# Double-buffered gathers, reordered layer-1 tiles and interleaved head layers in the CIN tower kernel

A Trainium2 kernel in raw Bass, reviewed for correctness before it was run.

## The reference

~~~python
import numpy as np
import jax
import jax.numpy as jnp
def _softmax(x, axis=-1):
    return jax.nn.softmax(x, axis=axis)
def _gelu(x):
    return jax.nn.gelu(x, approximate=True)
def _silu(x):
    return jax.nn.silu(x)
def _sigmoid(x):
    return jax.nn.sigmoid(x)
def _layernorm(x, axis=-1, eps=1e-05):
    m = jnp.mean(x, axis=axis, keepdims=True)
    v = jnp.var(x, axis=axis, keepdims=True)
    return (x - m) / jnp.sqrt(v + eps)
def _scatter_add(tgt, idx, src, axis=0):
    return tgt.at[idx].add(src)
def _segment_sum(src, seg, n):
    return jax.ops.segment_sum(src, seg, n)
kernel_name = 'mk_dlrm_tower_d1_rec_r8_109c0c'
def setup_inputs(seed: int=0):
    np.random.seed(seed)
    _w = jnp.asarray
    def _rec_inputs():
        import jax
        import jax.numpy as jnp
        _tk = jax.random.key(seed)
        dense_ctx = jax.random.normal(jax.random.fold_in(_tk, 190), (512, 16), jnp.float32)
        ids = jnp.stack([jax.random.randint(jax.random.fold_in(_tk, 200 + f), (512,), 0, v, jnp.int32) for f, v in enumerate([125000, 1250, 1250, 1000, 1250, 1000, 125000, 1000, 125000, 1000, 1000, 1000, 1250, 1250, 1250, 1250, 12500, 12500, 1000, 1000, 1250, 1250, 12500, 12500, 1250, 12500, 1250, 1000, 1250, 1000, 1000, 1000])], axis=1)
        tbl_0 = 0.05 * jax.random.normal(jax.random.fold_in(_tk, 500 + 0), (125000, 64), jnp.float32)
        tbl_1 = 0.05 * jax.random.normal(jax.random.fold_in(_tk, 500 + 1), (1250, 64), jnp.float32)
        tbl_2 = 0.05 * jax.random.normal(jax.random.fold_in(_tk, 500 + 2), (1250, 64), jnp.float32)
        tbl_3 = 0.05 * jax.random.normal(jax.random.fold_in(_tk, 500 + 3), (1000, 64), jnp.float32)
        tbl_4 = 0.05 * jax.random.normal(jax.random.fold_in(_tk, 500 + 4), (1250, 64), jnp.float32)
        tbl_5 = 0.05 * jax.random.normal(jax.random.fold_in(_tk, 500 + 5), (1000, 64), jnp.float32)
        tbl_6 = 0.05 * jax.random.normal(jax.random.fold_in(_tk, 500 + 6), (125000, 64), jnp.float32)
        tbl_7 = 0.05 * jax.random.normal(jax.random.fold_in(_tk, 500 + 7), (1000, 64), jnp.float32)
        tbl_8 = 0.05 * jax.random.normal(jax.random.fold_in(_tk, 500 + 8), (125000, 64), jnp.float32)
        tbl_9 = 0.05 * jax.random.normal(jax.random.fold_in(_tk, 500 + 9), (1000, 64), jnp.float32)
        tbl_10 = 0.05 * jax.random.normal(jax.random.fold_in(_tk, 500 + 10), (1000, 64), jnp.float32)
        tbl_11 = 0.05 * jax.random.normal(jax.random.fold_in(_tk, 500 + 11), (1000, 64), jnp.float32)
        tbl_12 = 0.05 * jax.random.normal(jax.random.fold_in(_tk, 500 + 12), (1250, 64), jnp.float32)
        tbl_13 = 0.05 * jax.random.normal(jax.random.fold_in(_tk, 500 + 13), (1250, 64), jnp.float32)
        tbl_14 = 0.05 * jax.random.normal(jax.random.fold_in(_tk, 500 + 14), (1250, 64), jnp.float32)
        tbl_15 = 0.05 * jax.random.normal(jax.random.fold_in(_tk, 500 + 15), (1250, 64), jnp.float32)
        tbl_16 = 0.05 * jax.random.normal(jax.random.fold_in(_tk, 500 + 16), (12500, 64), jnp.float32)
        tbl_17 = 0.05 * jax.random.normal(jax.random.fold_in(_tk, 500 + 17), (12500, 64), jnp.float32)
        tbl_18 = 0.05 * jax.random.normal(jax.random.fold_in(_tk, 500 + 18), (1000, 64), jnp.float32)
        tbl_19 = 0.05 * jax.random.normal(jax.random.fold_in(_tk, 500 + 19), (1000, 64), jnp.float32)
        tbl_20 = 0.05 * jax.random.normal(jax.random.fold_in(_tk, 500 + 20), (1250, 64), jnp.float32)
        tbl_21 = 0.05 * jax.random.normal(jax.random.fold_in(_tk, 500 + 21), (1250, 64), jnp.float32)
        tbl_22 = 0.05 * jax.random.normal(jax.random.fold_in(_tk, 500 + 22), (12500, 64), jnp.float32)
        tbl_23 = 0.05 * jax.random.normal(jax.random.fold_in(_tk, 500 + 23), (12500, 64), jnp.float32)
        tbl_24 = 0.05 * jax.random.normal(jax.random.fold_in(_tk, 500 + 24), (1250, 64), jnp.float32)
        tbl_25 = 0.05 * jax.random.normal(jax.random.fold_in(_tk, 500 + 25), (12500, 64), jnp.float32)
        tbl_26 = 0.05 * jax.random.normal(jax.random.fold_in(_tk, 500 + 26), (1250, 64), jnp.float32)
        tbl_27 = 0.05 * jax.random.normal(jax.random.fold_in(_tk, 500 + 27), (1000, 64), jnp.float32)
        tbl_28 = 0.05 * jax.random.normal(jax.random.fold_in(_tk, 500 + 28), (1250, 64), jnp.float32)
        tbl_29 = 0.05 * jax.random.normal(jax.random.fold_in(_tk, 500 + 29), (1000, 64), jnp.float32)
        tbl_30 = 0.05 * jax.random.normal(jax.random.fold_in(_tk, 500 + 30), (1000, 64), jnp.float32)
        tbl_31 = 0.05 * jax.random.normal(jax.random.fold_in(_tk, 500 + 31), (1000, 64), jnp.float32)
        _rk = jax.random.fold_in(_tk, 7)
        W_top1 = 0.0693375 * jax.random.normal(jax.random.fold_in(_tk, 801), (208, 512), jnp.float32)
        W_top2 = 0.0441942 * jax.random.normal(jax.random.fold_in(_tk, 802), (512, 256), jnp.float32)
        W_top3 = 0.0625 * jax.random.normal(jax.random.fold_in(_tk, 803), (256, 1), jnp.float32)
        b_top1 = jnp.zeros((512,), jnp.float32)
        b_top2 = jnp.zeros((256,), jnp.float32)
        return (dense_ctx, ids, tbl_0, tbl_1, tbl_2, tbl_3, tbl_4, tbl_5, tbl_6, tbl_7, tbl_8, tbl_9, tbl_10, tbl_11, tbl_12, tbl_13, tbl_14, tbl_15, tbl_16, tbl_17, tbl_18, tbl_19, tbl_20, tbl_21, tbl_22, tbl_23, tbl_24, tbl_25, tbl_26, tbl_27, tbl_28, tbl_29, tbl_30, tbl_31, W_top1, b_top1, W_top2, b_top2, W_top3)
    dense_ctx, ids, tbl_0, tbl_1, tbl_2, tbl_3, tbl_4, tbl_5, tbl_6, tbl_7, tbl_8, tbl_9, tbl_10, tbl_11, tbl_12, tbl_13, tbl_14, tbl_15, tbl_16, tbl_17, tbl_18, tbl_19, tbl_20, tbl_21, tbl_22, tbl_23, tbl_24, tbl_25, tbl_26, tbl_27, tbl_28, tbl_29, tbl_30, tbl_31, W_top1, b_top1, W_top2, b_top2, W_top3 = _rec_inputs()
    def _L0_rec_setup():
        import jax, jax.numpy as jnp
        import numpy as np
        F0 = 32
        D = 64
        B = 256
        def _cin_layer(h, h0, W, b):
            Hn = h.shape[1]
            Mn = h0.shape[1]
            Wr = W.reshape(W.shape[0], Hn, Mn)
            x = jnp.einsum('bhd,bmd,ohm->bod', h, h0, Wr) + b[None, :, None]
            return jax.nn.relu(x)
        key = jax.random.key(seed)
        k1, k2, k3 = jax.random.split(key, 3)
        inputs = jax.random.normal(k1, (B, F0, D), dtype=jnp.float32)
        W1 = jax.random.normal(k2, (128, F0 * F0), dtype=jnp.float32) * (1.0 / np.sqrt(F0 * F0))
        b1 = jnp.zeros((128,), dtype=jnp.float32)
        W2 = jax.random.normal(k3, (128, 64 * F0), dtype=jnp.float32) * (1.0 / np.sqrt(64 * F0))
        b2 = jnp.zeros((128,), dtype=jnp.float32)
        return {'inputs': inputs, 'W1': W1, 'b1': b1, 'W2': W2, 'b2': b2}
    _L0_rec_all = _L0_rec_setup()
    _L0_rec_in = {k: v for k, v in _L0_rec_all.items() if k in ('W1', 'b1', 'W2', 'b2')}
    del _L0_rec_all
    return {'dense_ctx': dense_ctx, 'ids': ids, 'tbl_0': tbl_0, 'tbl_1': tbl_1, 'tbl_2': tbl_2, 'tbl_3': tbl_3, 'tbl_4': tbl_4, 'tbl_5': tbl_5, 'tbl_6': tbl_6, 'tbl_7': tbl_7, 'tbl_8': tbl_8, 'tbl_9': tbl_9, 'tbl_10': tbl_10, 'tbl_11': tbl_11, 'tbl_12': tbl_12, 'tbl_13': tbl_13, 'tbl_14': tbl_14, 'tbl_15': tbl_15, 'tbl_16': tbl_16, 'tbl_17': tbl_17, 'tbl_18': tbl_18, 'tbl_19': tbl_19, 'tbl_20': tbl_20, 'tbl_21': tbl_21, 'tbl_22': tbl_22, 'tbl_23': tbl_23, 'tbl_24': tbl_24, 'tbl_25': tbl_25, 'tbl_26': tbl_26, 'tbl_27': tbl_27, 'tbl_28': tbl_28, 'tbl_29': tbl_29, 'tbl_30': tbl_30, 'tbl_31': tbl_31, 'W_top1': W_top1, 'b_top1': b_top1, 'W_top2': W_top2, 'b_top2': b_top2, 'W_top3': W_top3, 'L0_rec_W1': _L0_rec_in['W1'], 'L0_rec_b1': _L0_rec_in['b1'], 'L0_rec_W2': _L0_rec_in['W2'], 'L0_rec_b2': _L0_rec_in['b2']}
def reference(dense_ctx, ids, tbl_0, tbl_1, tbl_2, tbl_3, tbl_4, tbl_5, tbl_6, tbl_7, tbl_8, tbl_9, tbl_10, tbl_11, tbl_12, tbl_13, tbl_14, tbl_15, tbl_16, tbl_17, tbl_18, tbl_19, tbl_20, tbl_21, tbl_22, tbl_23, tbl_24, tbl_25, tbl_26, tbl_27, tbl_28, tbl_29, tbl_30, tbl_31, W_top1, b_top1, W_top2, b_top2, W_top3, L0_rec_W1, L0_rec_b1, L0_rec_W2, L0_rec_b2):
    import jax
    import jax.numpy as jnp
    def _L0_rec_ref(inputs, W1, b1, W2, b2):
        import jax, jax.numpy as jnp
        import numpy as np
        F0 = 32
        D = 64
        B = 256
        def _cin_layer(h, h0, W, b):
            Hn = h.shape[1]
            Mn = h0.shape[1]
            Wr = W.reshape(W.shape[0], Hn, Mn)
            x = jnp.einsum('bhd,bmd,ohm->bod', h, h0, Wr) + b[None, :, None]
            return jax.nn.relu(x)
        h0 = inputs
        x1 = _cin_layer(h0, h0, W1, b1)
        next_hidden = x1[:, :64]
        direct1 = x1[:, 64:]
        direct2 = _cin_layer(next_hidden, h0, W2, b2)
        result = jnp.concatenate([direct1, direct2], axis=1)
        return jnp.sum(result, axis=-1)
    e = jnp.stack([tbl_0[ids[:, 0]], tbl_1[ids[:, 1]], tbl_2[ids[:, 2]], tbl_3[ids[:, 3]], tbl_4[ids[:, 4]], tbl_5[ids[:, 5]], tbl_6[ids[:, 6]], tbl_7[ids[:, 7]], tbl_8[ids[:, 8]], tbl_9[ids[:, 9]], tbl_10[ids[:, 10]], tbl_11[ids[:, 11]], tbl_12[ids[:, 12]], tbl_13[ids[:, 13]], tbl_14[ids[:, 14]], tbl_15[ids[:, 15]], tbl_16[ids[:, 16]], tbl_17[ids[:, 17]], tbl_18[ids[:, 18]], tbl_19[ids[:, 19]], tbl_20[ids[:, 20]], tbl_21[ids[:, 21]], tbl_22[ids[:, 22]], tbl_23[ids[:, 23]], tbl_24[ids[:, 24]], tbl_25[ids[:, 25]], tbl_26[ids[:, 26]], tbl_27[ids[:, 27]], tbl_28[ids[:, 28]], tbl_29[ids[:, 29]], tbl_30[ids[:, 30]], tbl_31[ids[:, 31]]], axis=1)
    z = _L0_rec_ref(e, L0_rec_W1, L0_rec_b1, L0_rec_W2, L0_rec_b2)
    z = z.reshape(z.shape[0], -1)
    h = jnp.concatenate([z, dense_ctx], axis=1)
    h = jnp.maximum(h @ W_top1 + b_top1, 0.0)
    h = jnp.maximum(h @ W_top2 + b_top2, 0.0)
    y = h @ W_top3
    return y
_drawn_inputs = setup_inputs
def setup_inputs(seed=0):
    import zlib
    import numpy as np
    out = dict(_drawn_inputs(seed))
    spreads = {'b_top1': (0.0, 2.0),
     'b_top2': (0.0, 2.0),
     'L0_rec_b1': (0.0, 0.325),
     'L0_rec_b2': (0.0, 0.718)}
    factors = {'tbl_0': 8.0,
     'tbl_1': 8.0,
     'tbl_2': 8.0,
     'tbl_3': 8.0,
     'tbl_4': 8.0,
     'tbl_5': 8.0,
     'tbl_6': 8.0,
     'tbl_7': 8.0,
     'tbl_8': 8.0,
     'tbl_9': 8.0,
     'tbl_10': 8.0,
     'tbl_11': 8.0,
     'tbl_12': 8.0,
     'tbl_13': 8.0,
     'tbl_14': 8.0,
     'tbl_15': 8.0,
     'tbl_16': 8.0,
     'tbl_17': 8.0,
     'tbl_18': 8.0,
     'tbl_19': 8.0,
     'tbl_20': 8.0,
     'tbl_21': 8.0,
     'tbl_22': 8.0,
     'tbl_23': 8.0,
     'tbl_24': 8.0,
     'tbl_25': 8.0,
     'tbl_26': 8.0,
     'tbl_27': 8.0,
     'tbl_28': 8.0,
     'tbl_29': 8.0,
     'tbl_30': 8.0,
     'tbl_31': 8.0,
     'L0_rec_W1': 8.0,
     'L0_rec_W2': 8.0,
     'dense_ctx': 8.0}
    for name, (base, spread) in spreads.items():
        noise = np.random.default_rng([zlib.crc32(name.encode()), seed]).standard_normal(out[name].shape)
        drawn = base * np.exp(spread * noise) if base else spread * noise
        out[name] = jnp.asarray(drawn.astype(out[name].dtype))
    for name, factor in factors.items():
        out[name] = (out[name] * factor).astype(out[name].dtype)
    return out
~~~

## The kernel before

This version passed the check below.

~~~python
from contextlib import ExitStack
import concourse.bass as bass
from concourse import mybir
ALU = mybir.AluOpType
ACT = mybir.ActivationFunctionType
F32 = mybir.dt.float32
F32R = mybir.dt.float32r
I32 = mybir.dt.int32
P = 128
BANK = 512
B, F, D = 512, 32, 64
NC = 2
N = NC * BANK
UB = N // D
U = B // UB
Q = P // F
NG = UB // Q
T1 = 4
A_ARR, B_ARR = 4, 4
HG, MG = 64 // A_ARR, F // B_ARR
T2 = A_ARR * B_ARR
L1T = 1 + T1
PER = L1T + T2
RING = 8
SPLIT = (2, 5, 7, 10, 12, 14)
HRING = 3
HI = 1 + len(SPLIT)
CTX = 16
N1, N2 = 512, 256
HEAD_PARTS = (slice(0, B - UB), slice(B - UB, B))
HEAD_LOADS = 6
def build(nc, ids, offs, table, w1a, w1b, w1x, b1, w2, b2, wt1z1, wt1z2, bt1, wt2, bt2, wt3, ctxT, out):
    rows = nc.dram_tensor("rows", (U, 2 * F, N), F32, kind="Internal").ap()
    def fields(offset, dims):
        return bass.AP(rows.tensor, offset * N, [[2 * F * N, U]] + [[s * N, n] for s, n in dims] + [[1, N]])
    rep_src = fields(0, [(0, Q), (1, F)])
    roll_src = [fields(4 * t, [(1, Q), (1, F)]) for t in range(T1)]
    far_src = fields(F // 2, [(0, 3), (1, F)])
    b_src = [fields(MG * j, [(0, HG), (1, MG)]) for j in range(B_ARR)]
    store_dst = [bass.AP(rows.tensor, copy * F * N, [[2 * F * N, U], [NG * D, Q], [N, F], [1, NG * D]]) for copy in range(2)]
    ctx = ExitStack()
    with ctx:
        def sb(name, shape, dt=F32):
            return ctx.enter_context(nc.sbuf_tensor(name, shape, dt))
        def pb(name, shape):
            return ctx.enter_context(nc.psum_tensor(name, shape, F32))
        def sem(name):
            return ctx.enter_context(nc.semaphore(name))
        ids_sb = sb("ids_sb", [P, U * NG], I32)
        offs_sb = sb("offs_sb", [P, 1], I32)
        idx = sb("idx", [P, U * NG], I32)
        idx_now = sb("idx_now", [P, NG], I32)
        gathered = sb("gathered", [P, NG * D])
        rep = sb("rep", [P, N])
        roll = [sb(f"roll{t}", [P, N]) for t in range(T1)]
        far = sb("far", [3 * F, N])
        hb = [sb(f"hb{j}", [P, N]) for j in range(B_ARR)]
        xa = [sb(f"xa{i}", [P, N]) for i in range(A_ARR)]
        x1 = sb("x1", [P, N])
        feat1 = [sb(f"feat1_{t}", [P, N]) for t in range(T1)]
        feat2 = [sb(f"feat2_{s}", [P, N]) for s in range(RING)]
        feat_x = sb("feat_x", [3 * F, N])
        part_x = sb("part_x", [3 * F, N], F32R)
        part = [sb(f"part{s}", [P, N], F32R) for s in range(HRING)]
        rest = [sb(f"rest{s}", [P, N], F32R) for s in range(HRING)]
        w1a_sb = sb("w1a_sb", [P, T1, P])
        w1b_sb = sb("w1b_sb", [P, T1, P])
        w1_sb = sb("w1_sb", [P, T1, P])
        w1x_sb = sb("w1x_sb", [3 * F, P])
        w1x_r = sb("w1x_r", [3 * F, P], F32R)
        w2_sb = sb("w2_sb", [P, T2, P])
        w2_part = sb("w2_part", [P, T2, P], F32R)
        w2_rest = sb("w2_rest", [P, T2, P], F32R)
        b1_sb, b2_sb = sb("b1_sb", [P, 1]), sb("b2_sb", [P, 1])
        wt1z1_sb, wt1z2_sb = sb("wt1z1_sb", [P, N1]), sb("wt1z2_sb", [P, N1])
        bt1_sb = sb("bt1_sb", [P, N1 // P])
        wt2_sb = sb("wt2_sb", [P, N1 // P, N2])
        bt2_sb = sb("bt2_sb", [P, N2 // P])
        wt3_sb = sb("wt3_sb", [P, N2 // P])
        z1_now, z2_now = sb("z1_now", [P, UB]), sb("z2_now", [P, UB])
        z1, z2 = sb("z1", [P, B]), sb("z2", [P, B])
        t1 = sb("t1", [P, N1 // P, B])
        t2 = sb("t2", [P, N2 // P, B])
        y_sb = sb("y_sb", [1, B])
        x1_ps = pb("x1_ps", [P, N])
        top2_ps = x1_ps[:, 0:N2 // P * B].rearrange("p (n b) -> p n b", b=B)
        x2_ps = pb("x2_ps", [P, N])
        head_ps = pb("head_ps", [P, N1 // P, B])
        y_ps = head_ps[0:1, 0, :]
        s_ids, s_idx, s_idx_now = sem("s_ids"), sem("s_idx"), sem("s_idx_now")
        s_gather, s_store = sem("s_gather"), sem("s_store")
        s_w1, s_w2, s_bias, s_head = sem("s_w1"), sem("s_w2"), sem("s_bias"), sem("s_head")
        s_ctx = sem("s_ctx")
        s_rep, s_far = sem("s_rep"), sem("s_far")
        s_roll = [sem(f"s_roll{t}") for t in range(T1)]
        s_hb = [sem(f"s_hb{j}") for j in range(B_ARR)]
        s_xa = [sem(f"s_xa{i}") for i in range(A_ARR)]
        s_w1_ready, s_w2_part, s_w2_rest = sem("s_w1_ready"), sem("s_w2_part"), sem("s_w2_rest")
        s_feat = sem("s_feat")
        s_part = sem("s_part")
        s_rest = sem("s_rest")
        s_tile = sem("s_tile")
        s_x1, s_x2 = sem("s_x1"), sem("s_x2")
        s_z1, s_z2 = sem("s_z1"), sem("s_z2")
        s_top1, s_t1, s_top2, s_t2 = sem("s_top1"), sem("s_t1"), sem("s_top2"), sem("s_t2")
        s_y_ps, s_y, s_out = sem("s_y_ps"), sem("s_y"), sem("s_out")
        def first1(turn):
            return turn * PER + L1T
        def first2(turn):
            return turn * PER + 2 * L1T
        def first_split(turn):
            return turn * HI + 1
        block = ctx.enter_context(nc.Block())
        @block.gpsimd
        def _(pool):
            pool.dma_start(ids_sb[:], ids).then_inc(s_ids, 16)
            pool.dma_start(offs_sb[:], offs).then_inc(s_ids, 16)
            pool.wait_ge(s_ids, 32)
            nc.gpsimd.tensor_tensor(idx[:], ids_sb[:], offs_sb[:].to_broadcast([P, U * NG]), ALU.add).then_inc(s_idx, 1)
            pool.wait_ge(s_idx, 1)
            with pool.Fori(0, U) as u:
                nc.gpsimd.tensor_copy(idx_now[:], idx[:, bass.ds(u * NG, NG)]).then_inc(s_idx_now, 1)
                pool.wait_ge(s_idx_now, u + 1)
                pool.nop(nofuse=True)
                for g in range(NG):
                    pool.indirect_dma_start(
                        gathered[:, g * D:(g + 1) * D], None, table,
                        bass.IndirectOffsetOnAxis(ap=idx_now[:, g:g + 1], axis=0)).then_inc(s_gather, 16)
                pool.wait_ge(s_gather, (u + 1) * (16 * NG))
                pool.nop(nofuse=True)
                for dst in store_dst:
                    pool.dma_start(dst[u], gathered[:]).then_inc(s_store, 16)
                pool.wait_ge(s_store, (u + 1) * 32)
                pool.nop(nofuse=True)
        @block.sync
        def _(sp):
            def load_layer1(unit):
                sp.wait_ge(s_store, (unit + 1) * 32)
                sp.nop(nofuse=True)
                sp.dma_start(rep[:], rep_src[unit]).then_inc(s_rep, 16)
                sp.dma_start(far[:], far_src[unit]).then_inc(s_far, 16)
                for t in range(T1):
                    sp.dma_start(roll[t][:], roll_src[t][unit]).then_inc(s_roll[t], 16)
            def load_b(unit, j):
                sp.dma_start(hb[j][:], b_src[j][unit]).then_inc(s_hb[j], 16)
            def load_a(i):
                src = x1[i:i + (HG - 1) * MG + 1:MG]
                sp.dma_start(xa[i][:], src.unsqueeze(1).to_broadcast([HG, MG, N])).then_inc(s_xa[i], 16)
            def turn(t, last=False):
                if not last:
                    sp.wait_ge(s_feat, first1(t) + L1T)
                    load_layer1(t + 2)
                m = first2(t)
                sp.wait_ge(s_x1, t + 2)
                sp.nop(nofuse=True)
                for i in range(A_ARR - 1):
                    sp.wait_ge(s_feat, m + B_ARR * (i + 1))
                    load_a(i)
                for j in range(B_ARR):
                    sp.wait_ge(s_feat, m + T2 - B_ARR + j + 1)
                    sp.nop(nofuse=True)
                    load_b(t + 1, j)
                load_a(A_ARR - 1)
            sp.dma_start(w1a_sb[:], w1a).then_inc(s_w1, 16)
            sp.dma_start(w1b_sb[:], w1b).then_inc(s_w1, 16)
            sp.dma_start(w1x_sb[:], w1x).then_inc(s_w1, 16)
            sp.dma_start(b1_sb[:], b1).then_inc(s_bias, 16)
            sp.dma_start(b2_sb[:], b2).then_inc(s_bias, 16)
            load_layer1(0)
            for j in range(B_ARR):
                load_b(0, j)
            sp.dma_start(w2_sb[:], w2).then_inc(s_w2, 16)
            sp.wait_ge(s_feat, L1T)
            load_layer1(1)
            sp.wait_ge(s_x1, 1)
            for i in range(A_ARR):
                load_a(i)
            for dst, src in ((wt1z1_sb, wt1z1), (wt1z2_sb, wt1z2), (bt1_sb, bt1),
                             (wt2_sb, wt2), (bt2_sb, bt2), (wt3_sb, wt3)):
                sp.dma_start(dst[:], src).then_inc(s_head, 16)
            with sp.Fori(0, U - 2) as t:
                turn(t)
            turn(U - 2, last=True)
            sp.wait_ge(s_z1, U)
            sp.dma_start(z1[0:(CTX - 1) * MG + 1:MG], ctxT).then_inc(s_ctx, 16)
            sp.wait_ge(s_y, 1)
            sp.dma_start(out.rearrange("b o -> o b"), y_sb[:]).then_inc(s_out, 16)
            sp.wait_ge(s_out, 16)
        @block.vector
        def _(dve):
            def form_rest(dst, value, rounded, n):
                dve.wait_ge(s_part, n + 1)
                nc.vector.tensor_tensor(dst, value, rounded.bitcast(F32), ALU.subtract).then_inc(s_rest, 1)
            def layer1(unit, m, split, before=None):
                dve.wait_ge(s_rep, (unit + 1) * 16)
                dve.wait_ge(s_far, (unit + 1) * 16)
                if before is not None:
                    dve.wait_ge(s_tile, before + 1)
                nc.vector.tensor_tensor(feat_x[:], rep[0:3 * F], far[:], ALU.mult).then_inc(s_feat, 1)
                for t in range(T1):
                    dve.wait_ge(s_roll[t], (unit + 1) * 16)
                    if before is not None:
                        dve.wait_ge(s_tile, before + 1 + t + 1)
                    nc.vector.tensor_tensor(feat1[t][:], rep[:], roll[t][:], ALU.mult).then_inc(s_feat, 1)
                    if t == 0:
                        dve.wait_ge(s_feat, m + 1)
                        form_rest(part_x[F:2 * F], feat_x[F:2 * F], part_x[F:2 * F], split)
            def layer2(unit, m, split, before=None):
                def rest_of(k):
                    q = SPLIT[k]
                    form_rest(rest[k % HRING][:], feat2[q % RING][:], part[k % HRING][:], split + k)
                for q in range(T2):
                    i, j = divmod(q, B_ARR)
                    if j == 0:
                        dve.wait_ge(s_xa[i], (unit + 1) * 16)
                    if i == 0:
                        dve.wait_ge(s_hb[j], (unit + 1) * 16)
                    if q >= RING:
                        dve.wait_ge(s_tile, m + q - RING + 1)
                    elif before is not None:
                        dve.wait_ge(s_tile, before + T2 + q - RING + 1)
                    nc.vector.tensor_tensor(feat2[q % RING][:], xa[i][:], hb[j][:], ALU.mult).then_inc(s_feat, 1)
                    if q - 1 in SPLIT:
                        rest_of(SPLIT.index(q - 1))
            dve.wait_ge(s_w1, 48)
            nc.vector.tensor_tensor(w1_sb[:], w1a_sb[:], w1b_sb[:], ALU.add).then_inc(s_w1_ready, 1)
            nc.vector.tensor_copy(w1x_r[:], w1x_sb[:]).then_inc(s_w1_ready, 1)
            dve.wait_ge(s_w1_ready, 2)
            nc.vector.tensor_tensor(w1x_r[2 * F:3 * F], w1x_sb[2 * F:3 * F], w1x_r[2 * F:3 * F].bitcast(F32),
                                    ALU.subtract).then_inc(s_w1_ready, 1)
            layer1(0, 0, 0)
            dve.wait_ge(s_w2, 16)
            nc.vector.tensor_copy(w2_part[:], w2_sb[:]).then_inc(s_w2_part, 1)
            dve.wait_ge(s_w2_part, 1)
            nc.vector.tensor_tensor(w2_rest[:], w2_sb[:], w2_part[:].bitcast(F32), ALU.subtract).then_inc(s_w2_rest, 1)
            layer1(1, first1(0), first_split(0), before=0)
            layer2(0, first2(0), first_split(0) + 1)
            with dve.Fori(1, U - 1) as t:
                layer1(t + 1, first1(t), first_split(t), before=first1(t - 1))
                layer2(t, first2(t), first_split(t) + 1, before=first2(t - 1))
            layer2(U - 1, first1(U - 1), first_split(U - 1), before=first2(U - 2))
            dve.wait_ge(s_y_ps, len(HEAD_PARTS))
            nc.vector.tensor_copy(y_sb[:], y_ps).then_inc(s_y, 1)
        @block.scalar
        def _(act):
            def round_x(m, before=None):
                act.wait_ge(s_feat, m + 1)
                if before is not None:
                    act.wait_ge(s_tile, before + 1)
                nc.scalar.activation(part_x[:], feat_x[:], ACT.Copy).then_inc(s_part, 1)
            def round_part(k, m, before=None):
                q = SPLIT[k]
                act.wait_ge(s_feat, m + q + 1)
                if k >= HRING:
                    act.wait_ge(s_tile, m + SPLIT[k - HRING] + 1)
                elif before is not None:
                    act.wait_ge(s_tile, before + SPLIT[k - HRING] + 1)
                nc.scalar.activation(part[k % HRING][:], feat2[q % RING][:], ACT.Copy).then_inc(s_part, 1)
            def relu_sums(samples, src, bias, dst, sums, done):
                for b in samples:
                    last = nc.scalar.activation(dst[:, b * D:(b + 1) * D], src[:, b * D:(b + 1) * D], ACT.Relu,
                                                bias=bias[:], accum_out=sums[:, b:b + 1])
                if UB - 1 in samples:
                    last.then_inc(done, 1)
            def keep(sums, kept, unit, read, done):
                act.wait_ge(read, unit + 1)
                nc.scalar.activation(kept[:, bass.ds(unit * UB, UB)], sums[:], ACT.Copy).then_inc(done, 1)
            def drain1(samples, unit, m, first=False):
                if 0 in samples:
                    act.wait_ge(s_tile, m + L1T)
                    if not first:
                        act.wait_ge(s_z1, unit)
                        for i in range(A_ARR):
                            act.wait_ge(s_xa[i], unit * 16)
                relu_sums(samples, x1_ps, b1_sb, x1, z1_now, s_x1)
            def drain2(unit, m, first=False):
                act.wait_ge(s_tile, m + T2)
                if not first:
                    act.wait_ge(s_z2, unit)
                relu_sums(range(UB), x2_ps, b2_sb, x2_ps, z2_now, s_x2)
                keep(z2_now, z2, unit, s_x2, s_z2)
            def turn(t, before1, before2=None):
                m1, m2 = first1(t), first2(t)
                round_x(m1, before1)
                if before2 is not None:
                    drain2(t - 1, before2)
                pieces = [range(UB)[UB * k // 4:UB * (k + 1) // 4] for k in range(4)]
                for k in range(len(SPLIT)):
                    if k < 4:
                        drain1(pieces[k], t + 1, m1)
                    round_part(k, m2, before2)
                keep(z1_now, z1, t + 1, s_x1, s_z1)
            act.wait_ge(s_bias, 32)
            round_x(0)
            drain1(range(UB), 0, 0, first=True)
            keep(z1_now, z1, 0, s_x1, s_z1)
            turn(0, 0)
            with act.Fori(1, U - 1) as t:
                turn(t, first1(t - 1), first2(t - 1))
            drain2(U - 2, first2(U - 2))
            for k in range(len(SPLIT)):
                round_part(k, first1(U - 1), first2(U - 2))
            drain2(U - 1, first1(U - 1))
            act.wait_ge(s_head, 16 * HEAD_LOADS)
            for h, cols in enumerate(HEAD_PARTS):
                for n in range(N1 // P):
                    act.wait_ge(s_top1, h * (N1 // P) + n + 1)
                    nc.scalar.activation(t1[:, n, cols], head_ps[:, n, cols], ACT.Relu,
                                         bias=bt1_sb[:, n:n + 1]).then_inc(s_t1, 1)
                for n in range(N2 // P):
                    act.wait_ge(s_top2, h * (N2 // P) + n + 1)
                    nc.scalar.activation(t2[:, n, cols], top2_ps[:, n, cols], ACT.Relu,
                                         bias=bt2_sb[:, n:n + 1]).then_inc(s_t2, 1)
        @block.tensor
        def _(pe):
            def chunks(ps, w, x, start, stop):
                for c in range(NC):
                    last = nc.tensor.matmul(ps[:, c * BANK:(c + 1) * BANK], w, x[:, c * BANK:(c + 1) * BANK],
                                            start=start, stop=stop)
                return last
            def layer1(unit, m, split, first=False):
                if not first:
                    pe.wait_ge(s_x1, unit)
                pe.wait_ge(s_part, split + 1)
                pe.wait_ge(s_rest, split + 1)
                chunks(x1_ps, w1x_r[:], part_x, True, False).then_inc(s_tile, 1)
                for t in range(T1):
                    pe.wait_ge(s_feat, m + 1 + t + 1)
                    chunks(x1_ps, w1_sb[:, t, :], feat1[t], False, t == T1 - 1).then_inc(s_tile, 1)
            def layer2(unit, m, split, first=False):
                if not first:
                    pe.wait_ge(s_x2, unit)
                for q in range(T2):
                    start, stop = q == 0, q == T2 - 1
                    if q in SPLIT:
                        k = SPLIT.index(q)
                        pe.wait_ge(s_part, split + k + 1)
                        chunks(x2_ps, w2_part[:, q, :], part[k % HRING], start, False)
                        chunks(x2_ps, w2_rest[:, q, :], part[k % HRING], False, False)
                        pe.wait_ge(s_rest, split + k + 1)
                        last = chunks(x2_ps, w2_part[:, q, :], rest[k % HRING], False, stop)
                    else:
                        pe.wait_ge(s_feat, m + q + 1)
                        last = chunks(x2_ps, w2_sb[:, q, :], feat2[q % RING], start, stop)
                    last.then_inc(s_tile, 1)
            pe.wait_ge(s_w1_ready, 3)
            layer1(0, 0, 0, first=True)
            pe.wait_ge(s_w2_rest, 1)
            layer1(1, first1(0), first_split(0))
            layer2(0, first2(0), first_split(0) + 1, first=True)
            with pe.Fori(1, U - 1) as t:
                layer1(t + 1, first1(t), first_split(t))
                layer2(t, first2(t), first_split(t) + 1)
            layer2(U - 1, first1(U - 1), first_split(U - 1))
            pe.wait_ge(s_head, 16 * HEAD_LOADS)
            pe.wait_ge(s_ctx, 16)
            for h, cols in enumerate(HEAD_PARTS):
                pe.wait_ge(s_z2, U - 1 + h)
                for n in range(N1 // P):
                    w = slice(n * P, (n + 1) * P)
                    nc.tensor.matmul(head_ps[:, n, cols], wt1z1_sb[:, w], z1[:, cols], start=True, stop=False)
                    nc.tensor.matmul(head_ps[:, n, cols], wt1z2_sb[:, w], z2[:, cols],
                                     start=False, stop=True).then_inc(s_top1, 1)
                for n in range(N2 // P):
                    for k in range(N1 // P):
                        if n == 0:
                            pe.wait_ge(s_t1, h * (N1 // P) + k + 1)
                        last = nc.tensor.matmul(top2_ps[:, n, cols], wt2_sb[:, k, n * P:(n + 1) * P],
                                                t1[:, k, cols], start=k == 0, stop=k == N1 // P - 1)
                    last.then_inc(s_top2, 1)
                for k in range(N2 // P):
                    pe.wait_ge(s_t2, h * (N2 // P) + k + 1)
                    last = nc.tensor.matmul(y_ps[:, cols], wt3_sb[:, k:k + 1], t2[:, k, cols],
                                            start=k == 0, stop=k == N2 // P - 1)
                last.then_inc(s_y_ps, 1)
def kernel(**inputs):
    import numpy as np
    import concourse.bacc as bacc
    from concourse.bass_utils import run_bass_kernel_spmd
    x = {k: np.ascontiguousarray(v) for k, v in inputs.items()}
    tables = [x[f"tbl_{f}"] for f in range(F)]
    starts = np.cumsum([0] + [t.shape[0] for t in tables[:-1]]).astype(np.int32)
    f = np.arange(F)
    far = (f + F // 2) % F
    order = np.array([(r % MG % 4) * HG + r // MG + (64 if r % MG >= 4 else 0) for r in range(P)])
    w1 = x["L0_rec_W1"].reshape(P, F, F)[order]
    shift = np.arange(Q * T1).reshape(T1, Q)
    to = (f[None, None, :] + shift[:, :, None]) % F
    frm = np.broadcast_to(f, to.shape)
    w1a = w1[:, frm, to].transpose(2, 3, 1, 0).reshape(P, T1, P)
    w1b = w1[:, to, frm].transpose(2, 3, 1, 0).reshape(P, T1, P).copy()
    w1b[:F, 0] = 0.0
    w1x = np.tile(w1[:, f, far].T, (3, 1))
    w2 = x["L0_rec_W2"].reshape(P, A_ARR, HG, B_ARR, MG).transpose(2, 4, 1, 3, 0).reshape(P, T2, P)
    top1 = x["W_top1"]
    direct = order >= 64
    wt1z1 = np.zeros((P, N1), top1.dtype)
    wt1z1[direct] = top1[order[direct] - 64]
    wt1z1[0:(CTX - 1) * MG + 1:MG] = top1[64 + P:]
    arrays = {
        "ids": x["ids"].reshape(U, Q, NG, F).transpose(1, 3, 0, 2).reshape(P, U * NG),
        "offs": np.tile(starts, Q).reshape(P, 1),
        "table": np.concatenate(tables, axis=0),
        "w1a": w1a, "w1b": w1b, "w1x": w1x, "b1": x["L0_rec_b1"][order].reshape(P, 1),
        "w2": w2, "b2": x["L0_rec_b2"].reshape(P, 1),
        "wt1z1": wt1z1, "wt1z2": top1[64:64 + P],
        "bt1": x["b_top1"].reshape(N1 // P, P).T,
        "wt2": x["W_top2"].reshape(N1 // P, P, N2).transpose(1, 0, 2),
        "bt2": x["b_top2"].reshape(N2 // P, P).T,
        "wt3": x["W_top3"].reshape(N2 // P, P).T,
        "ctxT": x["dense_ctx"].T,
    }
    nc = bacc.Bacc("TRN2", target_bir_lowering=False, num_devices=1)
    feed, aps = {}, []
    for name, a in arrays.items():
        a = np.ascontiguousarray(a)
        feed["in_" + name] = a
        aps.append(nc.dram_tensor("in_" + name, a.shape, mybir.dt.from_np(a.dtype), kind="ExternalInput").ap())
    aps.append(nc.dram_tensor("out_y", (B, 1), F32, kind="ExternalOutput").ap())
    build(nc, *aps)
    return run_bass_kernel_spmd(nc, [feed], core_ids=[0]).results[0]["out_y"]
~~~

## The change

The change hides latency at the start, in the steady state and at the end of the kernel. The gather loop works on two buffers with a semaphore pair each, so that unit u+1 is gathered while unit u is stored. The layer-1 tile with the half-way offset is formed and multiplied later in the unit, so that its rounding and remainder are off the critical path. In the tail, the top MLP for the first 30 units is interleaved with the last layer-2 pass and with the head of the last two units.

~~~diff
--- before.py
+++ after.py
@@ -20,15 +20,18 @@
 HG, MG = 64 // A_ARR, F // B_ARR
 T2 = A_ARR * B_ARR
 L1T = 1 + T1
 PER = L1T + T2
+FAR = "far"
+FORM1 = (0, 1, FAR, 2, 3)
+MULT1 = (0, 1, 2, FAR, 3)
 RING = 8
 SPLIT = (2, 5, 7, 10, 12, 14)
 HRING = 3
 HI = 1 + len(SPLIT)
 CTX = 16
 N1, N2 = 512, 256
-HEAD_PARTS = (slice(0, B - UB), slice(B - UB, B))
+HEAD_PARTS = (slice(0, B - 2 * UB), slice(B - 2 * UB, B))
 HEAD_LOADS = 6
 def build(nc, ids, offs, table, w1a, w1b, w1x, b1, w2, b2, wt1z1, wt1z2, bt1, wt2, bt2, wt3, ctxT, out):
     rows = nc.dram_tensor("rows", (U, 2 * F, N), F32, kind="Internal").ap()
     def fields(offset, dims):
@@ -48,10 +51,10 @@
             return ctx.enter_context(nc.semaphore(name))
         ids_sb = sb("ids_sb", [P, U * NG], I32)
         offs_sb = sb("offs_sb", [P, 1], I32)
         idx = sb("idx", [P, U * NG], I32)
-        idx_now = sb("idx_now", [P, NG], I32)
-        gathered = sb("gathered", [P, NG * D])
+        idx_now = sb("idx_now", [P, 2, NG], I32)
+        gathered = [sb(f"gathered{g}", [P, NG * D]) for g in range(2)]
         rep = sb("rep", [P, N])
         roll = [sb(f"roll{t}", [P, N]) for t in range(T1)]
         far = sb("far", [3 * F, N])
         hb = [sb(f"hb{j}", [P, N]) for j in range(B_ARR)]
@@ -87,9 +90,9 @@
         x2_ps = pb("x2_ps", [P, N])
         head_ps = pb("head_ps", [P, N1 // P, B])
         y_ps = head_ps[0:1, 0, :]
         s_ids, s_idx, s_idx_now = sem("s_ids"), sem("s_idx"), sem("s_idx_now")
-        s_gather, s_store = sem("s_gather"), sem("s_store")
+        s_gather, s_store = [[sem(f"{n}{g}") for g in range(2)] for n in ("s_gather", "s_store")]
         s_w1, s_w2, s_bias, s_head = sem("s_w1"), sem("s_w2"), sem("s_bias"), sem("s_head")
         s_ctx = sem("s_ctx")
         s_rep, s_far = sem("s_rep"), sem("s_far")
         s_roll = [sem(f"s_roll{t}") for t in range(T1)]
@@ -112,45 +115,53 @@
             return turn * HI + 1
         block = ctx.enter_context(nc.Block())
         @block.gpsimd
         def _(pool):
-            pool.dma_start(ids_sb[:], ids).then_inc(s_ids, 16)
-            pool.dma_start(offs_sb[:], offs).then_inc(s_ids, 16)
+            def gather(u, g):
+                nc.gpsimd.tensor_copy(idx_now[:, g], idx[:, bass.ds(u * NG, NG)]).then_inc(s_idx_now, 1)
+                pool.wait_ge(s_idx_now, u + 1)
+                pool.nop(nofuse=True)
+                for n in range(NG):
+                    pool.indirect_dma_start(
+                        gathered[g][:, n * D:(n + 1) * D], None, table,
+                        bass.IndirectOffsetOnAxis(ap=idx_now[:, g, n:n + 1], axis=0)).then_inc(s_gather[g], 16)
+            def store(turn, g):
+                pool.wait_ge(s_gather[g], (turn + 1) * (16 * NG))
+                pool.nop(nofuse=True)
+                for dst in store_dst:
+                    pool.dma_start(dst[turn * 2 + g], gathered[g][:]).then_inc(s_store[g], 16)
             pool.wait_ge(s_ids, 32)
             nc.gpsimd.tensor_tensor(idx[:], ids_sb[:], offs_sb[:].to_broadcast([P, U * NG]), ALU.add).then_inc(s_idx, 1)
             pool.wait_ge(s_idx, 1)
-            with pool.Fori(0, U) as u:
-                nc.gpsimd.tensor_copy(idx_now[:], idx[:, bass.ds(u * NG, NG)]).then_inc(s_idx_now, 1)
-                pool.wait_ge(s_idx_now, u + 1)
-                pool.nop(nofuse=True)
-                for g in range(NG):
-                    pool.indirect_dma_start(
-                        gathered[:, g * D:(g + 1) * D], None, table,
-                        bass.IndirectOffsetOnAxis(ap=idx_now[:, g:g + 1], axis=0)).then_inc(s_gather, 16)
-                pool.wait_ge(s_gather, (u + 1) * (16 * NG))
-                pool.nop(nofuse=True)
-                for dst in store_dst:
-                    pool.dma_start(dst[u], gathered[:]).then_inc(s_store, 16)
-                pool.wait_ge(s_store, (u + 1) * 32)
-                pool.nop(nofuse=True)
+            gather(0, 0)
+            gather(1, 1)
+            with pool.Fori(0, U // 2 - 1) as turn:
+                for g in range(2):
+                    store(turn, g)
+                for g in range(2):
+                    pool.wait_ge(s_store[g], (turn + 1) * 32)
+                    gather((turn + 1) * 2 + g, g)
+            for g in range(2):
+                store(U // 2 - 1, g)
         @block.sync
         def _(sp):
-            def load_layer1(unit):
-                sp.wait_ge(s_store, (unit + 1) * 32)
+            def load_layer1(unit, pair, g):
+                sp.wait_ge(s_store[g], (pair + 1) * 32)
                 sp.nop(nofuse=True)
                 sp.dma_start(rep[:], rep_src[unit]).then_inc(s_rep, 16)
-                sp.dma_start(far[:], far_src[unit]).then_inc(s_far, 16)
                 for t in range(T1):
                     sp.dma_start(roll[t][:], roll_src[t][unit]).then_inc(s_roll[t], 16)
+                    if t == 1:
+                        sp.dma_start(far[:], far_src[unit]).then_inc(s_far, 16)
             def load_b(unit, j):
                 sp.dma_start(hb[j][:], b_src[j][unit]).then_inc(s_hb[j], 16)
             def load_a(i):
                 src = x1[i:i + (HG - 1) * MG + 1:MG]
                 sp.dma_start(xa[i][:], src.unsqueeze(1).to_broadcast([HG, MG, N])).then_inc(s_xa[i], 16)
-            def turn(t, last=False):
-                if not last:
+            def turn(t, pair=None, g=0):
+                if pair is not None:
                     sp.wait_ge(s_feat, first1(t) + L1T)
-                    load_layer1(t + 2)
+                    load_layer1(t + 2, pair, g)
                 m = first2(t)
                 sp.wait_ge(s_x1, t + 2)
                 sp.nop(nofuse=True)
                 for i in range(A_ARR - 1):
@@ -160,28 +171,32 @@
                     sp.wait_ge(s_feat, m + T2 - B_ARR + j + 1)
                     sp.nop(nofuse=True)
                     load_b(t + 1, j)
                 load_a(A_ARR - 1)
+            sp.dma_start(ids_sb[:], ids).then_inc(s_ids, 16)
+            sp.dma_start(offs_sb[:], offs).then_inc(s_ids, 16)
             sp.dma_start(w1a_sb[:], w1a).then_inc(s_w1, 16)
             sp.dma_start(w1b_sb[:], w1b).then_inc(s_w1, 16)
             sp.dma_start(w1x_sb[:], w1x).then_inc(s_w1, 16)
             sp.dma_start(b1_sb[:], b1).then_inc(s_bias, 16)
             sp.dma_start(b2_sb[:], b2).then_inc(s_bias, 16)
-            load_layer1(0)
-            for j in range(B_ARR):
+            load_layer1(0, 0, 0)
+            sp.wait_ge(s_feat, L1T)
+            load_layer1(1, 0, 1)
+            load_b(0, 0)
+            sp.dma_start(w2_sb[:], w2).then_inc(s_w2, 16)
+            for j in range(1, B_ARR):
                 load_b(0, j)
-            sp.dma_start(w2_sb[:], w2).then_inc(s_w2, 16)
-            sp.wait_ge(s_feat, L1T)
-            load_layer1(1)
             sp.wait_ge(s_x1, 1)
             for i in range(A_ARR):
                 load_a(i)
             for dst, src in ((wt1z1_sb, wt1z1), (wt1z2_sb, wt1z2), (bt1_sb, bt1),
                              (wt2_sb, wt2), (bt2_sb, bt2), (wt3_sb, wt3)):
                 sp.dma_start(dst[:], src).then_inc(s_head, 16)
-            with sp.Fori(0, U - 2) as t:
-                turn(t)
-            turn(U - 2, last=True)
+            with sp.Fori(0, U // 2 - 1) as pair:
+                for g in range(2):
+                    turn(pair * 2 + g, pair + 1, g)
+            turn(U - 2)
             sp.wait_ge(s_z1, U)
             sp.dma_start(z1[0:(CTX - 1) * MG + 1:MG], ctxT).then_inc(s_ctx, 16)
             sp.wait_ge(s_y, 1)
             sp.dma_start(out.rearrange("b o -> o b"), y_sb[:]).then_inc(s_out, 16)
@@ -192,19 +207,20 @@
                 dve.wait_ge(s_part, n + 1)
                 nc.vector.tensor_tensor(dst, value, rounded.bitcast(F32), ALU.subtract).then_inc(s_rest, 1)
             def layer1(unit, m, split, before=None):
                 dve.wait_ge(s_rep, (unit + 1) * 16)
-                dve.wait_ge(s_far, (unit + 1) * 16)
-                if before is not None:
-                    dve.wait_ge(s_tile, before + 1)
-                nc.vector.tensor_tensor(feat_x[:], rep[0:3 * F], far[:], ALU.mult).then_inc(s_feat, 1)
-                for t in range(T1):
-                    dve.wait_ge(s_roll[t], (unit + 1) * 16)
+                for n, t in enumerate(FORM1):
+                    if t == FAR:
+                        dve.wait_ge(s_far, (unit + 1) * 16)
+                        out, a, b = feat_x[:], rep[0:3 * F], far[:]
+                    else:
+                        dve.wait_ge(s_roll[t], (unit + 1) * 16)
+                        out, a, b = feat1[t][:], rep[:], roll[t][:]
                     if before is not None:
-                        dve.wait_ge(s_tile, before + 1 + t + 1)
-                    nc.vector.tensor_tensor(feat1[t][:], rep[:], roll[t][:], ALU.mult).then_inc(s_feat, 1)
-                    if t == 0:
-                        dve.wait_ge(s_feat, m + 1)
+                        dve.wait_ge(s_tile, before + MULT1.index(t) + 1)
+                    nc.vector.tensor_tensor(out, a, b, ALU.mult).then_inc(s_feat, 1)
+                    if n == FORM1.index(FAR) + 1:
+                        dve.wait_ge(s_feat, m + n)
                         form_rest(part_x[F:2 * F], feat_x[F:2 * F], part_x[F:2 * F], split)
             def layer2(unit, m, split, before=None):
                 def rest_of(k):
                     q = SPLIT[k]
@@ -228,13 +244,13 @@
             dve.wait_ge(s_w1_ready, 2)
             nc.vector.tensor_tensor(w1x_r[2 * F:3 * F], w1x_sb[2 * F:3 * F], w1x_r[2 * F:3 * F].bitcast(F32),
                                     ALU.subtract).then_inc(s_w1_ready, 1)
             layer1(0, 0, 0)
+            layer1(1, first1(0), first_split(0), before=0)
             dve.wait_ge(s_w2, 16)
             nc.vector.tensor_copy(w2_part[:], w2_sb[:]).then_inc(s_w2_part, 1)
             dve.wait_ge(s_w2_part, 1)
             nc.vector.tensor_tensor(w2_rest[:], w2_sb[:], w2_part[:].bitcast(F32), ALU.subtract).then_inc(s_w2_rest, 1)
-            layer1(1, first1(0), first_split(0), before=0)
             layer2(0, first2(0), first_split(0) + 1)
             with dve.Fori(1, U - 1) as t:
                 layer1(t + 1, first1(t), first_split(t), before=first1(t - 1))
                 layer2(t, first2(t), first_split(t) + 1, before=first2(t - 1))
@@ -243,11 +259,11 @@
             nc.vector.tensor_copy(y_sb[:], y_ps).then_inc(s_y, 1)
         @block.scalar
         def _(act):
             def round_x(m, before=None):
-                act.wait_ge(s_feat, m + 1)
+                act.wait_ge(s_feat, m + FORM1.index(FAR) + 1)
                 if before is not None:
-                    act.wait_ge(s_tile, before + 1)
+                    act.wait_ge(s_tile, before + MULT1.index(FAR) + 1)
                 nc.scalar.activation(part_x[:], feat_x[:], ACT.Copy).then_inc(s_part, 1)
             def round_part(k, m, before=None):
                 q = SPLIT[k]
                 act.wait_ge(s_feat, m + q + 1)
@@ -285,12 +301,24 @@
                 if before2 is not None:
                     drain2(t - 1, before2)
                 pieces = [range(UB)[UB * k // 4:UB * (k + 1) // 4] for k in range(4)]
                 for k in range(len(SPLIT)):
+                    round_part(k, m2, before2)
                     if k < 4:
                         drain1(pieces[k], t + 1, m1)
-                    round_part(k, m2, before2)
                 keep(z1_now, z1, t + 1, s_x1, s_z1)
+            def relu_top1(h):
+                cols = HEAD_PARTS[h]
+                for n in range(N1 // P):
+                    act.wait_ge(s_top1, h * (N1 // P) + n + 1)
+                    nc.scalar.activation(t1[:, n, cols], head_ps[:, n, cols], ACT.Relu,
+                                         bias=bt1_sb[:, n:n + 1]).then_inc(s_t1, 1)
+            def relu_top2(h):
+                cols = HEAD_PARTS[h]
+                for n in range(N2 // P):
+                    act.wait_ge(s_top2, h * (N2 // P) + n + 1)
+                    nc.scalar.activation(t2[:, n, cols], top2_ps[:, n, cols], ACT.Relu,
+                                         bias=bt2_sb[:, n:n + 1]).then_inc(s_t2, 1)
             act.wait_ge(s_bias, 32)
             round_x(0)
             drain1(range(UB), 0, 0, first=True)
             keep(z1_now, z1, 0, s_x1, s_z1)
@@ -299,19 +327,13 @@
                 turn(t, first1(t - 1), first2(t - 1))
             drain2(U - 2, first2(U - 2))
             for k in range(len(SPLIT)):
                 round_part(k, first1(U - 1), first2(U - 2))
+            relu_top1(0)
             drain2(U - 1, first1(U - 1))
-            act.wait_ge(s_head, 16 * HEAD_LOADS)
-            for h, cols in enumerate(HEAD_PARTS):
-                for n in range(N1 // P):
-                    act.wait_ge(s_top1, h * (N1 // P) + n + 1)
-                    nc.scalar.activation(t1[:, n, cols], head_ps[:, n, cols], ACT.Relu,
-                                         bias=bt1_sb[:, n:n + 1]).then_inc(s_t1, 1)
-                for n in range(N2 // P):
-                    act.wait_ge(s_top2, h * (N2 // P) + n + 1)
-                    nc.scalar.activation(t2[:, n, cols], top2_ps[:, n, cols], ACT.Relu,
-                                         bias=bt2_sb[:, n:n + 1]).then_inc(s_t2, 1)
+            relu_top2(0)
+            relu_top1(1)
+            relu_top2(1)
         @block.tensor
         def _(pe):
             def chunks(ps, w, x, start, stop):
                 for c in range(NC):
@@ -320,14 +342,17 @@
                 return last
             def layer1(unit, m, split, first=False):
                 if not first:
                     pe.wait_ge(s_x1, unit)
-                pe.wait_ge(s_part, split + 1)
-                pe.wait_ge(s_rest, split + 1)
-                chunks(x1_ps, w1x_r[:], part_x, True, False).then_inc(s_tile, 1)
-                for t in range(T1):
-                    pe.wait_ge(s_feat, m + 1 + t + 1)
-                    chunks(x1_ps, w1_sb[:, t, :], feat1[t], False, t == T1 - 1).then_inc(s_tile, 1)
+                for n, t in enumerate(MULT1):
+                    if t == FAR:
+                        pe.wait_ge(s_part, split + 1)
+                        pe.wait_ge(s_rest, split + 1)
+                        w, x = w1x_r[:], part_x
+                    else:
+                        pe.wait_ge(s_feat, m + FORM1.index(t) + 1)
+                        w, x = w1_sb[:, t, :], feat1[t]
+                    chunks(x1_ps, w, x, n == 0, n == L1T - 1).then_inc(s_tile, 1)
             def layer2(unit, m, split, first=False):
                 if not first:
                     pe.wait_ge(s_x2, unit)
                 for q in range(T2):
@@ -350,30 +375,41 @@
             layer2(0, first2(0), first_split(0) + 1, first=True)
             with pe.Fori(1, U - 1) as t:
                 layer1(t + 1, first1(t), first_split(t))
                 layer2(t, first2(t), first_split(t) + 1)
-            layer2(U - 1, first1(U - 1), first_split(U - 1))
-            pe.wait_ge(s_head, 16 * HEAD_LOADS)
-            pe.wait_ge(s_ctx, 16)
-            for h, cols in enumerate(HEAD_PARTS):
-                pe.wait_ge(s_z2, U - 1 + h)
+            def top1(h, units):
+                cols = HEAD_PARTS[h]
+                pe.wait_ge(s_z2, units)
                 for n in range(N1 // P):
                     w = slice(n * P, (n + 1) * P)
                     nc.tensor.matmul(head_ps[:, n, cols], wt1z1_sb[:, w], z1[:, cols], start=True, stop=False)
                     nc.tensor.matmul(head_ps[:, n, cols], wt1z2_sb[:, w], z2[:, cols],
                                      start=False, stop=True).then_inc(s_top1, 1)
+            def top2(h):
+                cols = HEAD_PARTS[h]
                 for n in range(N2 // P):
                     for k in range(N1 // P):
                         if n == 0:
                             pe.wait_ge(s_t1, h * (N1 // P) + k + 1)
                         last = nc.tensor.matmul(top2_ps[:, n, cols], wt2_sb[:, k, n * P:(n + 1) * P],
                                                 t1[:, k, cols], start=k == 0, stop=k == N1 // P - 1)
                     last.then_inc(s_top2, 1)
+            def top3(h):
+                cols = HEAD_PARTS[h]
                 for k in range(N2 // P):
                     pe.wait_ge(s_t2, h * (N2 // P) + k + 1)
                     last = nc.tensor.matmul(y_ps[:, cols], wt3_sb[:, k:k + 1], t2[:, k, cols],
                                             start=k == 0, stop=k == N2 // P - 1)
                 last.then_inc(s_y_ps, 1)
+            pe.wait_ge(s_head, 16 * HEAD_LOADS)
+            pe.wait_ge(s_ctx, 16)
+            top1(0, U - 2)
+            layer2(U - 1, first1(U - 1), first_split(U - 1))
+            top2(0)
+            top1(1, U)
+            top3(0)
+            top2(1)
+            top3(1)
 def kernel(**inputs):
     import numpy as np
     import concourse.bacc as bacc
     from concourse.bass_utils import run_bass_kernel_spmd
~~~

## The check

The check is the build for the chip, then a run in the instruction-level simulator with its race detector on. The run must end, and the outputs must be finite and agree with the reference within bounds. The ways it can end:

A. it passes
B. a data race: two accesses to the same memory (SBUF, PSUM or DRAM) that nothing orders, a PSUM bank conflict among them
C. a semaphore race: a wait that different increments can meet, or an increment or clear that is not ordered with a wait and can change what the wait sees
D. deadlock or hang: instructions wait on each other for ever, whether the build finds the cycle, the simulator stops, or the run times out
E. NaN or inf turns up in an output or on the way
F. wrong values: finite, but they differ from the reference by more than the check allows
G. a read of memory that was never written or still holds another tile's data, or an access out of bounds
H. the build refuses the kernel: no space, an operand or instruction that the hardware rules do not allow, or a check of the builder such as low-precision accumulation
I. the chip stops the program with an error

## The review, before the run

**Gather pipeline.** `gather(0,0)` and `gather(1,1)` bring `s_idx_now` to 2. Trips 0..14 then gather units 2..31, each waiting for `u + 1`.
- `gathered[g]` is refilled only after `s_store[g] >= (turn+1)*32`, which is two stores of 16 per turn.
- `idx_now[:, g]` is rewritten only after `store` waited for `(turn+1)*64` on `s_gather[g]`.
- SP loads unit 2(pair+1)+g after `s_store[g] >= (pair+2)*32`, which is the right count; the last value is 512.
- `ids` and `offs` now load on SP, with no wait before them. Safe.

**Layer-1 order.** `FORM1` places far third, so `round_x` waits for m+3 and the remainder for m+n = m+3.
- PE waits m+1, m+2, m+4, then part and rest, then m+5. This matches the increments.
- The reuse waits use `MULT1.index`, the order in which PE increments `s_tile`. `part_x` waits for before+4.
- `start` is on n==0 and `stop` on n==4. Safe.

**Prologue.** DVE's `layer1(1)` needs only `s_tile` from `layer1(0)`, the reloads after `s_feat >= 5`, and `round_x`. The w2 split follows, and PE waits for `s_w2_rest`. No cycle.

**ScalarE turn.** `round_part(k)` now comes before `drain1(pieces[k])`. Part 3 needs feature 10 of the current layer 2 and tile 2 done. Both rest on `xa` and `hb` loads from the previous SP turn, not on the drain now delayed. No cycle.

**Head, data order.** `top1(0, U - 2)` reads columns 0:480. `s_z2 >= 30` covers them, and the concurrent keep of unit 30 writes 480:496.
- z1 is ordered through `s_z1 >= 32`, the ctx DMA and `s_ctx`.
- ScalarE no longer waits for `s_head`, but `s_top1` follows PE's wait for it.
- `top2_ps` aliases `x1_ps`, whose last drain precedes `s_ctx`.
- Counts end at 8 for `s_top1` and `s_t1`, 4 for `s_top2` and `s_t2`, and 2 for `s_y_ps`.

**Head, banks: the least trusted place.** `head_ps` is [128, 4, 512] fp32, so each n is one bank. `y_ps = head_ps[0:1, 0, :]` lies in the bank of n=0.

The old PE order ran `top3(0)` before the second part's `top1`. ScalarE could not then be reading bank n=0 while y was written. The new order is `top2(0)`, `top1(1, U)`, `top3(0)`. ScalarE runs `relu_top2(0)`, then `relu_top1(1)`.

- `top3(0)` waits only for `s_t2` 1 and 2, which `relu_top2(0)` gives. It writes partition 0, columns 0:480 of bank n=0.
- `relu_top1(1)` at n=0 waits for `s_top1 >= 5`, which `top1(1)` raised before `top3(0)` on PE. It reads all partitions, columns 480:512, of the same bank.

Neither waits for the other. They also overlap in time: the second `relu_top2(0)` activation releases the k=1 matmul of `top3(0)`, and ScalarE's next instruction is this read. `top1(1)` is only eight 32-column matmuls, while each `relu_top2(0)` activation covers 480 columns, so `s_top1` has normally reached 5 by then.

The bytes are disjoint, so values would survive in a byte-level model. The Trainium skill, on its page "PSUM — Partial Sum Buffer", says that two engines collide on one bank and 32-partition quadrant even at disjoint columns, with no arbitration. Partition 0 lies in quadrant 0, which ScalarE also reads.

`top3(1)` is safe, because `top2(1)` has waited for `s_t1 >= 8`.

**Space and numerics.** About 200 KiB of SBUF per partition and all eight PSUM banks, so it fits. Only the summation order changes.

Chances: A 19, B 70, C 2, D 3, E 1, F 2, G 1, H 1, I 1.

Forecast: B

## The result

The version failed with a data race.

~~~text
PsumBankConflict: PSUM bank conflict (core 0): Activation READ(head_ps) and the earlier PE WRITE(head_ps) both use PSUM bank 4, partitions 0-31, and nothing orders them: the earlier instruction is PE instruction #2137 and engine Activation is only synchronized with PE instructions through #2130. Two engines may not access one 2048-byte PSUM bank within the same 32-partition quadrant at the same time, reads included and whether or not their bytes overlap (here partitions 0-0 on PE and 0-127 on Activation): the bank is one single-ported RAM per partition and the hardware does not arbitrate. On trn2 the NEFF runs to completion and NRT reports TRAINIUM_NC_ERROR_TYPE_PSUM_COLLISION (NRT_EXEC_COMPLETED_WITH_ERR, code 1004), a colliding read can return corrupted data and a colliding Activation or DVE write is mostly dropped; measured for every pairing of a PE write, an Activation read or write and a DVE read or write in one block, clean across quadrants and across banks. Order the two with a semaphore wait, or put them on different banks. (neuron-cc's scheduler fences such pairs, in a pass concourse does not run; Tile serializes the accesses to each PSUM bank.)
Prior Instruction I-1367 :  PE Matmult wait:S[s_t2]>=1 out=[dt.float32@head_ps_set:[[2048, 1], [1, 480]]] in=[dt.float32@t2_set:[[1024, 128], [1, 480]], dt.float32@wt3_sb_set:[[2, 128], [1, 1]]] start_tensor_calc=True stop_tensor_calc=False tile_size=(128, 32) tile_position=(0, 0) 
Current Instruction I-978 : ACT Activation wait:S[s_top1]>=5 out=[dt.float32@t1_set+480:[[2048, 128], [1, 32]]] in=[dt.float32@head_ps_set+480:[[2048, 128], [1, 32]], dt.float32@bt1_sb_set:[[4, 128], [1, 1]], 1, 0] func=ActivationFunctionType.Relu  update:S[s_t1]++1
~~~

## The repair

A later version passed the same check. Against the failing version:

~~~diff
--- before.py
+++ after.py
@@ -89,7 +89,7 @@
         top2_ps = x1_ps[:, 0:N2 // P * B].rearrange("p (n b) -> p n b", b=B)
         x2_ps = pb("x2_ps", [P, N])
         head_ps = pb("head_ps", [P, N1 // P, B])
-        y_ps = head_ps[0:1, 0, :]
+        y_ps = x2_ps[0:1, 0:B]
         s_ids, s_idx, s_idx_now = sem("s_ids"), sem("s_idx"), sem("s_idx_now")
         s_gather, s_store = [[sem(f"{n}{g}") for g in range(2)] for n in ("s_gather", "s_store")]
         s_w1, s_w2, s_bias, s_head = sem("s_w1"), sem("s_w2"), sem("s_bias"), sem("s_head")
~~~

## Why

**The fault.** The output row shares a PSUM bank with the first head layer: `y_ps = head_ps[0:1, 0, :]`. `head_ps` is `[P, N1 // P, B]` in fp32 with B = 512, so each index n fills one 2 KiB bank. The row is partition 0 of the n = 0 bank, which the message calls bank 4. That line is not part of the change. The change alters the order around it.

**The old order.** PE ran top1, top2 and top3 of part 0 before any matmul of part 1. ScalarE's read of part 1 at n = 0 waits for `s_top1` >= 5. Only PE's part-1 top1 raises it to 5, and that came after top3 of part 0. The wait therefore also ordered the read behind part 0's y matmuls.

**The new order.** PE runs `top2(0)`, `top1(1, U)`, `top3(0)`. ScalarE runs `relu_top2(0)`, then `relu_top1(1)`.
- `top1(0, U - 2)` brings `s_top1` to 4, and the n = 0 pair of `top1(1, U)` brings it to 5. That is all that `relu_top1(1)` waits for at n = 0.
- Six matmuls follow on PE (n = 1, 2, 3, two each), then the k = 0 matmul of `top3(0)`, which waits for `s_t2` >= 1.
- The first activation of `relu_top2(0)` raises `s_t2` to 1. ScalarE issues it before the read, so it cannot report that the read is done.

Neither instruction waits for the other. The numbers agree: ScalarE is synchronized through PE #2130, and the write is #2137. The gap fits six matmuls and then the y matmul, if #2130 is the one that raised `s_top1` to 5.

The columns are disjoint: PE writes 480 from column 0 on partition 0, and ScalarE reads 32 from column 480 on partitions 0 to 127. They share the bank and the quadrant of partitions 0-31, which is what the checker tests.

**The repair.** Its single changed line is `y_ps = x2_ps[0:1, 0:B]`. This moves the row to the first bank of `x2_ps`, which the head layers do not use. The earlier users of that bank are already ordered before it:
- PE's own layer-2 writes come earlier in its program.
- ScalarE's drain of the last unit ends with `keep`, which waits for `s_x2` and then raises `s_z2` to 32. `top1(1, U)` waits for `s_z2` >= 32, and `top3(0)` follows it on PE.
- DVE reads the row only after `dve.wait_ge(s_y_ps, len(HEAD_PARTS))`.

So the line cures the fault by removing the shared bank, and keeps the new interleaving. The repaired version passed the check. Nothing in that diff is unrelated.

**Not settled.** The message shows missing order, not that the two accesses coincided in time. It names one pair. By the code, the k = 1 matmul of `top3(0)` is equally unordered with the same read, but no message reports it. Putting `top3(0)` back before `top1(1, U)` would also restore the order (not run).

## On a chip

It can do harm on a chip. The Trainium skill's page "PSUM — Partial Sum Buffer" gives measurements of a TensorE write against a ScalarE read in one bank and quadrant, disjoint columns included: the run ends with status 1004 and the read mostly returns wrong data (a smaller share of it for smaller footprints), which here would enter `t1`. The two must overlap in time for that, and nothing shown settles whether they would on hardware.

## The review in hindsight

The review named the fault and its letter. The deciding step was to map `y_ps` to the n = 0 bank of `head_ps`, and then to ask what still ordered `top3(0)` against `relu_top1(1)` once PE's order had become `top2(0)`, `top1(1, U)`, `top3(0)`. It went on from disjoint bytes to the bank and quadrant rule.

One small difference: it argued overlap in time through the k = 1 matmul, released by the second `relu_top2(0)` activation. The tool reported the k = 0 matmul, with `wait:S[s_t2]>=1`. Its remark "Neither waits for the other" covers both; with the shared bank and quadrant, that is all the checker needs.

## What to carry to other kernels

When instructions are reordered on one engine, list the pairs that the old program order protected without a semaphore of their own, and look again for what orders each. For PSUM, draw up that list by bank and 32-partition quadrant, not by bytes, and include small results placed as views inside another tensor's bank. Of the producing engine's instructions, a semaphore wait covers none issued after the increment it waits for, so work moved behind that increment is no longer covered by that wait.
